# A change to a kernel

A Trainium2 kernel in Tile for eight cores. Each change is traced through the code before it is run; then its result is given, and at the end why.

## The inputs

From the reference program:

~~~python
kernel_name = 'mk_adaln_d1_jaxref_r8_c2e7fd'
_drawn_inputs = setup_float32
def setup_float32(seed: int=0):
    np.random.seed(seed)
    _w = jnp.asarray
    def _L0_attn_setup():
        import jax, jax.numpy as jnp
        import numpy as np
        B, L, C = (2, 512, 128)
        H, WIN = (16, 128)
        D = C // H
        key = jax.random.key(0)
        ks = jax.random.split(key, 9)
        s = 0.02
        return {'x': jax.random.normal(ks[0], (B, L, C), jnp.float32), 'wq': jax.random.normal(ks[1], (C, C), jnp.float32) * s, 'bq': jnp.zeros((C,), jnp.float32), 'wk': jax.random.normal(ks[2], (C, C), jnp.float32) * s, 'bk': jnp.zeros((C,), jnp.float32), 'wv': jax.random.normal(ks[3], (C, C), jnp.float32) * s, 'bv': jnp.zeros((C,), jnp.float32), 'wo': jax.random.normal(ks[4], (C, C), jnp.float32) * s, 'bo': jnp.zeros((C,), jnp.float32)}
    _L0_attn_in = _L0_attn_setup()
    def _L0_ffn_setup():
        import jax, jax.numpy as jnp
        import numpy as np
        W_SCALE = 0.02
        TOP_K = 2
        key = jax.random.key(0)
        ks = jax.random.split(key, 5)
        B, S, H, I, E = (2, 128, 128, 512, 8)
        return {'x': jax.random.normal(ks[0], (B, S, H), dtype=jnp.float32), 'gate': jax.random.normal(ks[1], (H, E), dtype=jnp.float32) * W_SCALE, 'experts_w1': jax.random.normal(ks[2], (E, H, I), dtype=jnp.float32) * W_SCALE, 'experts_w2': jax.random.normal(ks[3], (E, I, H), dtype=jnp.float32) * W_SCALE, 'experts_w3': jax.random.normal(ks[4], (E, H, I), dtype=jnp.float32) * W_SCALE}
    _L0_ffn_in = _L0_ffn_setup()
    _L0_c = _w((lambda *s: np.random.randn(*s).astype(np.float32) * 0.05)(8, 128))
    _L0_wmod = _w((lambda *s: np.random.randn(*s).astype(np.float32) * 0.05)(128, 6 * 128) * 128 ** (-0.5))
    _d = {'L0_attn_x': _L0_attn_in['x'], 'L0_attn_wq': _L0_attn_in['wq'], 'L0_attn_bq': _L0_attn_in['bq'], 'L0_attn_wk': _L0_attn_in['wk'], 'L0_attn_bk': _L0_attn_in['bk'], 'L0_attn_wv': _L0_attn_in['wv'], 'L0_attn_bv': _L0_attn_in['bv'], 'L0_attn_wo': _L0_attn_in['wo'], 'L0_attn_bo': _L0_attn_in['bo'], 'L0_ffn_gate': _L0_ffn_in['gate'], 'L0_ffn_experts_w1': _L0_ffn_in['experts_w1'], 'L0_ffn_experts_w2': _L0_ffn_in['experts_w2'], 'L0_ffn_experts_w3': _L0_ffn_in['experts_w3'], 'L0_c': _L0_c, 'L0_wmod': _L0_wmod}
    _x0 = _d['L0_attn_x']
    _d['L0_attn_x'] = jax.random.normal(jax.random.fold_in(jax.random.key(0), 1), (8, 256, 128), dtype=_x0.dtype)
    del _x0
    return _d
def setup_float32(seed=0):
    import zlib
    import numpy as np
    out = dict(_drawn_inputs(seed))
    spreads = {'L0_attn_bq': (0.0, 0.8),
     'L0_attn_bk': (0.0, 0.8),
     'L0_attn_bv': (0.0, 0.8),
     'L0_attn_bo': (0.0, 0.323)}
    factors = {'L0_attn_wq': 8.0,
     'L0_attn_wk': 8.0,
     'L0_attn_wv': 8.0,
     'L0_attn_wo': 8.0,
     'L0_ffn_gate': 8.0,
     'L0_ffn_experts_w1': 8.0,
     'L0_ffn_experts_w2': 8.0,
     'L0_ffn_experts_w3': 8.0}
    for name, (base, spread) in spreads.items():
        noise = np.random.default_rng([zlib.crc32(name.encode()), seed]).standard_normal(out[name].shape)
        drawn = base * np.exp(spread * noise) if base else spread * noise
        out[name] = jnp.asarray(drawn.astype(out[name].dtype))
    for name, factor in factors.items():
        out[name] = (out[name] * factor).astype(out[name].dtype)
    return out
def setup_inputs():
    return {k: jnp.asarray(v).astype(jnp.bfloat16) for k, v in setup_float32(0).items()}
~~~

## The kernel

This version passes the check below.

~~~python
from contextlib import ExitStack
import ml_dtypes
import numpy as np
import concourse.bass as bass
import concourse.tile as tile
from concourse import mybir
from concourse.libnrt import PhysicalAddress, get_dma_mask_from_physical, logical_to_physical_core_id
dt = mybir.dt
BF, F16, F32 = dt.bfloat16, dt.float16, dt.float32
AF = mybir.ActivationFunctionType
OP = mybir.AluOpType
SAFE = 1e-30
ALL = ("core_a", "core_b", "hbm")
def input_shard_spec():
    return {"L0_attn_x": (ALL, None, None), "L0_c": (ALL, None)}
C_ID, C_MJ, C_ON, C_MM, C_LO, C_N = 0, 128, 132, 260, 516, 772
def _consts():
    t = np.zeros((128, C_N), np.float32)
    i = np.arange(128)
    t[:, C_ID:C_ID + 128] = np.eye(128)
    for j in range(4):
        t[:, C_ON + 32 * j + 8 * j:C_ON + 32 * j + 8 * j + 8] = 1.0
        t[:, C_MJ + j] = (i % 32) // 8 == j
    t[:, C_MM:C_MM + 128] = i[:, None] <= i[None, :]
    t[:, C_MM + 128:C_MM + 256] = i[:, None] >= i[None, :]
    t[:, C_LO:C_LO + 128] = i[:, None] >= i[None, :]
    t[:, C_LO + 128:C_LO + 256] = i[:, None] <= i[None, :]
    t[64:, C_MM:C_MM + 64] = t[64:, C_MM + 192:C_MM + 256]
    t[:, C_MM:C_MM + 256] = (t[:, C_MM:C_MM + 256] - 1.0) * 1e38
    return t.astype(ml_dtypes.bfloat16)
def _counts():
    q = np.arange(256)
    r = np.concatenate([np.zeros(256), np.where(q < 128, 128 - q, q - 127)])
    return r[None].astype(ml_dtypes.bfloat16)
def kernel(tc: tile.TileContext, ins: dict, outs: list) -> None:
    nc = tc.nc
    V, S, G, T = nc.vector, nc.scalar, nc.gpsimd, nc.tensor
    out = outs[0]
    I = {k[3:]: v[:] for k, v in ins.items()}
    cdram = nc.inline_tensor(_consts(), name="ktable")
    sdram = nc.inline_tensor(np.repeat(np.eye(128, 4), 128, axis=1).astype(ml_dtypes.bfloat16), name="kselect")
    ndram = nc.inline_tensor(_counts(), name="kcounts")
    with ExitStack() as st:
        sb = st.enter_context(tc.tile_pool(name="sb", bufs=1))
        pp = st.enter_context(tc.tile_pool(name="pp", bufs=1, space=bass.MemoryType.PSUM))
        def t_(name, shape, d=F32):
            return sb.tile(shape, d, name=name)
        def bank(name, shape):
            return pp.tile(shape, F32, name=name, tag="bank", bufs=7)
        every = [t_("every%d" % t, [128, 8, 128], BF) for t in range(2)]
        okall = t_("okall", [128, 8, 1], BF)
        far = [nc.dram_tensor("far%d" % t, [8, 16, 1024], BF) for t in range(2)]
        cc = st.enter_context(tc.collective(replica_groups=[list(range(8))], shared_outs=[e[:] for e in every] + [okall[:]] + [f[:, :, :] for f in far], sems=5))
        st.enter_context(tc.manual_schedule())
        col = lambda a: a.rearrange("(k o) -> k o", o=1)
        row = lambda a: a.rearrange("(o k) -> o k", o=1)
        xi = t_("xi", [128, 2, 128], BF)
        nc.sync.dma_start(xi[:], I["attn_x"].rearrange("b (p t) c -> p (b t) c", t=2))
        ccol = t_("ccol", [128, 1], BF)
        nc.sync.dma_start(ccol[:], I["c"].rearrange("o k -> k o"))
        wmod = t_("wmod", [128, 768], BF)
        nc.sync.dma_start(wmod[:], I["wmod"])
        kt = t_("kt", [128, C_N], BF)
        nc.sync.dma_start(kt[:], cdram[:, :])
        wqkv = t_("wqkv", [128, 4, 128], BF)
        for i, n in enumerate(("wk", "wq", "wv")):
            nc.sync.dma_start(wqkv[:, i], I["attn_" + n])
        bcol = t_("bcol", [128, 2], BF)
        for i, n in enumerate(("bk", "bq")):
            nc.sync.dma_start(bcol[:, i:i + 1], col(I["attn_" + n]))
        bvrow = t_("bvrow", [1, 128], BF)
        nc.sync.dma_start(bvrow[:], row(I["attn_bv"]))
        cnt = t_("cnt", [1, 512], BF)
        nc.sync.dma_start(cnt[:], ndram[:, :])
        bocol = t_("bocol", [128, 1], BF)
        nc.sync.dma_start(bocol[:], col(I["attn_bo"]))
        nc.sync.dma_start(wqkv[:, 3], I["attn_wo"])
        xs = t_("xs", [128, 2, 128], BF)
        nc.sync.dma_start(xs[:], I["attn_x"].rearrange("b (t p) c -> p (b t) c", t=2))
        gate = t_("gate", [128, 8], BF)
        nc.sync.dma_start(gate[:], I["ffn_gate"])
        w1 = t_("w1", [128, 8, 512], BF)
        w3 = t_("w3", [128, 8, 512], BF)
        w2 = t_("w2", [128, 8, 4, 128], BF)
        for e in range(0, 8, 4):
            r, r2 = slice(e, e + 4), slice(4 - e, 8 - e)
            nc.sync.dma_start(w2[:, r2], I["ffn_experts_w2"][r2].rearrange("e (p q) h -> p e q h", q=4))
            nc.sync.dma_start(w1[:, r], I["ffn_experts_w1"][r].rearrange("e h i -> h e i"))
            nc.sync.dma_start(w3[:, r], I["ffn_experts_w3"][r].rearrange("e h i -> h e i"))
        sel = t_("sel", [128, 512], BF)
        nc.sync.dma_start(sel[:], sdram[:, :])
        warm = t_("warm", [128, 512], BF)
        V.memset(warm[:], 0.0)
        mhalf = t_("mhalf", [128, 2])
        V.memset(mhalf[:], -0.5)
        onesr = t_("onesr", [1, 256], BF)
        V.memset(onesr[:], 1.0)
        onesb = t_("onesb", [128, 128], BF)
        G.memset(onesb[:], 1.0)
        vm = t_("vm", [128, 2, 4 * 136], BF)
        G.memset(vm[:], 0.0)
        rwb = t_("rwb", [128, 128], BF)
        G.memset(rwb[:], 0.0)
        io = t_("io", [128, 8])
        G.iota(io[:], pattern=[[1, 8]], base=0, channel_multiplier=0, allow_small_or_imprecise_dtypes=True)
        pnd = pp.tile([128, 2, 256], F32, name="pnd", tag="nd", bufs=1)
        def dummy(n, w=256):
            for _ in range(n):
                T.matmul(pnd[:].rearrange("p a q -> p (a q)")[:, 0:w], lhsT=warm[:, 0:128], rhs=warm[:, 0:w], start=True, stop=True)
        dummy(13)
        def warm_up(n, dst, w=128):
            for _ in range(n):
                T.matmul(dst, lhsT=warm[:, 0:128], rhs=warm[:, 0:w], start=True, stop=True, skip_group_check=True)
        def rsqrt(mv, n):
            rs = t_("rs", [128, n])
            V.tensor_scalar(out=rs[:], in0=mv[:, 0:n, 1], scalar1=1e-5, scalar2=None, op0=OP.add)
            G.tensor_tensor(out=rs[:], in0=rs[:], in1=mhalf[:, 0:n], op=OP.pow)
            return rs
        def normed(src, mv, k, rs):
            hn = t_("hn", [128, 128], F16)
            V.tensor_scalar(out=hn[:], in0=src, scalar1=mv[:, k, 0:1], scalar2=rs[:, k:k + 1], op0=OP.subtract, op1=OP.mult)
            return hn
        sb_tile = sb.tile
        uid = [0]
        def t_(name, shape, d=F32):
            uid[0] += 1
            return sb_tile(shape, d, name="%s_%d" % (name, uid[0]))
        mv1 = t_("mv1", [128, 2, 2])
        s61 = t_("s61", [128, 2, 6])
        for t in range(2):
            V.bn_stats(s61[:, t], xi[:, t])
        c2 = t_("c2", [128, 1])
        V.tensor_scalar(out=c2[:], in0=ccol[:], scalar1=0.5, scalar2=None, op0=OP.mult)
        for t in range(2):
            V.bn_aggr(mv1[:, t], s61[:, t])
        rs1 = rsqrt(mv1, 2)
        th = t_("th", [128, 1])
        S.activation(th[:], ccol[:], AF.Tanh, scale=0.5)
        scf = t_("scf", [128, 1], F16)
        V.scalar_tensor_tensor(out=scf[:], in0=th[:], scalar=1.0, in1=c2[:], op0=OP.add, op1=OP.mult)
        pm = bank("pm", [128, 6])
        for i in range(6):
            T.matmul(pm[:, i:i + 1], lhsT=wmod[:, 128 * i:128 * i + 128], rhs=scf[:], start=True, stop=True)
        dummy(3)
        mod = t_("mod", [128, 6])
        V.tensor_copy(out=mod[:], in_=pm[:])
        hn1 = [normed(xi[:, t], mv1, t, rs1) for t in range(2)]
        V.tensor_scalar(out=mod[:, 1::3], in0=mod[:, 1::3], scalar1=1.0, scalar2=None, op0=OP.add)
        idf = t_("idf", [128, 128])
        S.copy(idf[:], kt[:, C_ID:C_ID + 128])
        mj = t_("mj", [128, 4])
        S.mul(mj[:], kt[:, C_MJ:C_MJ + 4], float(1.0 / np.sqrt(8.0)))
        bqk = t_("bqk", [128, 2])
        G.tensor_copy(out=bqk[:], in_=bcol[:])
        hT = t_("hT", [128, 256], F16)
        kT = t_("kT", [128, 256], F16)
        qm = t_("qm", [128, 4, 256], F16)
        pts = [bank("pt", [128, 128]) for t in range(2)]
        for t in range(2):
            T.matmul(pts[t][:], lhsT=hn1[t][:], rhs=kt[:, C_ID:C_ID + 128], start=True, stop=True)
        hTv = hT[:].rearrange("c (p t) -> c t p", t=2)
        V.tensor_scalar(out=hTv[:, 0], in0=pts[0][:], scalar1=mod[:, 1:2], scalar2=mod[:, 0:1], op0=OP.mult, op1=OP.add)
        S.activation(hTv[:, 1], pts[1][:], AF.Identity, scale=mod[:, 1:2], bias=mod[:, 0:1])
        ex = t_("ex", [128, 4, 4, 2, 4, 64], BF)
        rden = t_("rden", [128, 256])
        aT = t_("aT", [128, 256], F16)
        QR = [slice(64 * w, 64 * w + 64) for w in range(4)]
        def bias(w):
            tl = [bank("ps", [128, 2, 4, 64]) for g in range(4)]
            for g in range(4):
                T.matmul(tl[g][:, 1], lhsT=kt[:, C_ID:C_ID + 128],
                         rhs=kt[:, C_MM + 64 * w:C_MM + 64 * w + 64].rearrange("p (o q) -> p o q", o=1).to_broadcast([128, 4, 64]),
                         start=True, stop=False, skip_group_check=True)
            return tl
        def score(w, tl=None):
            qb = w // 2
            if w == 3:
                tl = [bank("ps", [128, 4, 64]) for _ in range(4)]
                for g in range(4):
                    pr = slice(32 * g, 32 * g + 32)
                    T.matmul(tl[g][:], lhsT=kT[pr, 128:256], rhs=qm[pr, :, QR[3]], start=True, stop=True, skip_group_check=True)
                return tl
            tl = tl or bias(w)
            for g in range(4):
                pr = slice(32 * g, 32 * g + 32)
                T.matmul(tl[g][:, 0], lhsT=kT[pr, 128 * qb:128 * qb + 128], rhs=qm[pr, :, QR[w]], start=False, stop=True,
                         skip_group_check=True)
            for g in range(4):
                pr = slice(32 * g, 32 * g + 32)
                if w == 0:
                    T.matmul(tl[g][0:64, 1], lhsT=kT[pr, 128:192], rhs=qm[pr, :, QR[0]], start=False, stop=True, skip_group_check=True,
                             tile_position=(32 * g, 0))
                    T.matmul(tl[g][64:128, 1], lhsT=kT[pr, 64:128], rhs=qm[pr, :, QR[3]], start=False, stop=True, skip_group_check=True,
                             tile_position=(32 * g, 64))
                else:
                    kb = 1 - qb
                    T.matmul(tl[g][:, 1], lhsT=kT[pr, 128 * kb:128 * kb + 128], rhs=qm[pr, :, QR[w]], start=False, stop=True,
                             skip_group_check=True)
            return tl
        def exps(w, tl):
            if w == 3:
                for g in range(4):
                    S.activation(ex[:, 3, g, 0], tl[g][:], AF.Exp)
                return
            for g in range(4):
                S.activation(ex[:, w, g], tl[g][:], AF.Exp)
        def av(qs, sl, kp, kb, qw, stop):
            n = len(qs)
            r = slice(64 * qs[0], 64 * qs[0] + 64 * n)
            for j in range(4):
                for k in range(2):
                    for g in range(4):
                        lh = vm[kp, kb, 128 * j + 32 * g:128 * j + 32 * g + 32] if k == 0 else kt[kp, C_ON + 32 * j:C_ON + 32 * j + 32]
                        T.matmul(pnd[32 * g:32 * g + 32, k, r], lhsT=lh, rhs=ex[kp, qw:qw + n, g, sl, j], start=False,
                                 stop=stop and j == 3, skip_group_check=True, tile_position=(kp.start, 32 * g))
        KA, KL, KH = slice(0, 128), slice(0, 64), slice(64, 128)
        tl1 = bias(1)
        def proj_in(i):
            p = bank("pi", [128, 256])
            T.matmul(p[:], lhsT=wqkv[:, i], rhs=hT[:], start=True, stop=True)
            return p
        def qmask(t, lo, hi):
            n = hi - lo
            V.scalar_tensor_tensor(out=qm[:, :, 128 * t + lo:128 * t + hi],
                                   in0=pq[:, 128 * t + lo:128 * t + hi].rearrange("c (o q) -> c o q", o=1).to_broadcast([128, 4, n]),
                                   scalar=bqk[:, 1:2], in1=mj[:].rearrange("c (j o) -> c j o", o=1).to_broadcast([128, 4, n]),
                                   op0=OP.add, op1=OP.mult)
        gc = t_("gc", [128, 3])
        sg2 = t_("sg2", [128, 2])
        ga2 = mod[:, 2::3]
        V.tensor_scalar(out=sg2[:], in0=ga2, scalar1=0.0, scalar2=2.0, op0=OP.is_ge, op1=OP.mult)
        V.tensor_scalar(out=sg2[:], in0=sg2[:], scalar1=1.0, scalar2=None, op0=OP.subtract)
        V.tensor_tensor(out=gc[:, 0:2], in0=ga2, in1=sg2[:], op=OP.mult)
        V.scalar_tensor_tensor(out=gc[:, 0:2], in0=gc[:, 0:2], scalar=0.25, in1=sg2[:], op0=OP.max, op1=OP.mult)
        pk = proj_in(0)
        S.activation(kT[:], pk[:], AF.Identity, bias=bqk[:, 0:1])
        pq = proj_in(1)
        qmask(0, 64, 128)
        qmask(0, 0, 64)
        qmask(1, 64, 128)
        dg = t_("dg", [128, 3, 128], F16)
        G.tensor_tensor(out=gc[:, 2:3], in0=gc[:, 0:1], in1=bocol[:], op=OP.mult)
        def diag():
            V.tensor_tensor(out=dg[:], in0=kt[:, C_ID:C_ID + 128].rearrange("p (o c) -> p o c", o=1).to_broadcast([128, 3, 128]),
                            in1=gc[:].rearrange("p (b o) -> p b o", o=1).to_broadcast([128, 3, 128]), op=OP.mult)
        def norm_a(lo, hi):
            r = slice(lo, hi)
            V.reciprocal(rden[:, r], pnd[:, 1, r])
            V.tensor_tensor(out=aT[:, r], in0=pnd[:, 0, r], in1=rden[:, r], op=OP.mult)
        def value():
            pv = pnd[:, 0].rearrange("p (b c) -> p b c", b=2)
            for kb in range(2):
                T.matmul(pv[:, kb], lhsT=hT[:, 128 * kb:128 * kb + 128], rhs=wqkv[:, 2], start=True, stop=False)
                T.matmul(pv[:, kb], lhsT=onesr[:, 0:128], rhs=bvrow[:], start=False, stop=True)
            for kb in range(2):
                V.tensor_copy(
                    out=vm[:, kb].rearrange("p (j x) -> p j x", x=136)[:, :, 0:128].rearrange("p j (g y) -> p j g y", y=32)[:, :, :, 0:8],
                    in_=pv[:, kb].rearrange("p (g j d) -> p j g d", g=4, j=4))
        exps(1, score(1, tl1))
        diag()
        value()
        qmask(1, 0, 64)
        exps(0, score(0))
        pg = bank("pg", [128, 256])
        T.matmul(pg[:], lhsT=onesb[:], rhs=dg[:, 0:2].rearrange("p a c -> p (a c)"), start=True, stop=True)
        gg = t_("gg", [128, 2, 128])
        V.tensor_copy(out=gg[:].rearrange("p a c -> p (a c)"), in_=pg[:])
        gbb = t_("gbb", [128, 128], BF)
        G.tensor_copy(out=gbb[:], in_=gg[:, 1])
        wog = t_("wog", [128, 128], F16)
        G.tensor_tensor(out=wog[:], in0=wqkv[:, 3], in1=gg[:, 0], op=OP.mult)
        gatef = t_("gatef", [128, 8])
        G.tensor_copy(out=gatef[:], in_=gate[:])
        T.matmul(pnd[:].rearrange("p a q -> p (a q)"), lhsT=onesr[:, 0:128], rhs=cnt[:], start=True, stop=False, skip_group_check=True)
        av([1], 1, KA, 1, 1, False)
        av([1], 0, KA, 0, 1, True)
        norm_a(64, 128)
        exps(2, score(2))
        w2g = t_("w2g", [128, 4, 4, 128], BF)
        def scale_w2(e, h):
            r = slice(2 * h, 2 * h + 2)
            G.tensor_tensor(out=w2g[:, e - 4, r], in0=w2[:, e, r],
                            in1=gbb[:].rearrange("p (o c) -> p o c", o=1).to_broadcast([128, 2, 128]), op=OP.mult)
        for h in range(4):
            scale_w2(4 + h // 2, h % 2)
        h2b = [t_("h2b", [128, 128], BF) for t in range(2)]
        h2f = [t_("h2f", [128, 128]) for t in range(2)]
        x2 = [t_("x2", [128, 128]) for t in range(2)]
        rwt = [t_("rwt", [128, 8]) for t in range(2)]
        def proj(t):
            py = bank("py", [128, 512])
            if t == 0:
                warm_up(1, py[:], 512)
            T.matmul(py[:, 0:128], lhsT=kt[:, C_ID:C_ID + 128], rhs=xs[:, t], start=True, stop=False)
            T.matmul(py[:, 0:128], lhsT=onesb[:], rhs=dg[:, 2], start=False, stop=False)
            T.matmul(py[:, 0:128], lhsT=aT[:, 128 * t:128 * t + 128], rhs=wog[:], start=False, stop=True)
            return py[:, 0:128]
        def resid_steps(t, py, into):
            s6 = t_("s6", [128, 6])
            V.bn_stats(s6[:], py)
            if t == 1:
                S.activation(x2[t][:], py, AF.Copy)
            yield
            mv = t_("mv", [128, 1, 2])
            V.bn_aggr(mv[:, 0], s6[:])
            yield
            into.extend([py if t == 0 else x2[t][:], mv, rsqrt(mv, 1)])
        def resid(t, py):
            into = []
            for _ in resid_steps(t, py, into):
                pass
            return into
        def norm2(t, src, mv, rs):
            hn = t_("hn", [128, 128])
            V.tensor_scalar(out=hn[:], in0=src, scalar1=mv[:, 0, 0:1], scalar2=rs[:, 0:1], op0=OP.subtract, op1=OP.mult)
            if t == 0:
                S.activation(x2[t][:], src, AF.Copy)
            return hn
        def h2_steps(t, hn):
            pt = bank("pt", [128, 512])
            if t == 0:
                warm_up(1, pt[:], 512)
            T.transpose(pt[:, 0:128], hn[:], idf[:])
            yield
            if t == 0:
                V.tensor_scalar(out=h2b[t][:], in0=pt[:, 0:128], scalar1=mod[:, 4:5], scalar2=mod[:, 3:4], op0=OP.mult, op1=OP.add)
                S.activation(h2f[t][:], pt[:, 0:128], AF.Identity, scale=mod[:, 4:5], bias=mod[:, 3:4])
            else:
                V.tensor_scalar(out=h2f[t][:], in0=pt[:, 0:128], scalar1=mod[:, 4:5], scalar2=mod[:, 3:4], op0=OP.mult, op1=OP.add)
            yield
            if t == 1:
                V.tensor_copy(out=h2b[t][:], in_=h2f[t][:])
        def h2(t, hn):
            for _ in h2_steps(t, hn):
                pass
        def route_steps(t, into):
            pl = bank("pl", [128, 8])
            mx, mi = t_("mx", [128, 8]), t_("mi", [128, 8], dt.uint32)
            dm, mif = t_("dm", [128, 1]), t_("mif", [128, 2])
            pick, sm, df = t_("pick", [128, 2, 8]), t_("sm", [128, 8]), t_("df", [128, 8])
            T.matmul(pl[:], lhsT=h2f[t][:], rhs=gatef[:], start=True, stop=True)
            yield
            V.max(mx[:], pl[:])
            yield
            V.max_index(mi[:], mx[:], pl[:])
            G.tensor_copy(out=mif[:], in_=mi[:, 0:2])
            for i in range(2):
                G.tensor_scalar(out=pick[:, i], in0=io[:], scalar1=mif[:, i:i + 1], scalar2=0.5, op0=OP.is_equal, op1=OP.mult)
            G.tensor_tensor(out=sm[:], in0=pick[:, 0], in1=pick[:, 1], op=OP.add)
            G.tensor_tensor(out=df[:], in0=pick[:, 1], in1=pick[:, 0], op=OP.subtract)
            yield
            V.tensor_tensor(out=dm[:], in0=mx[:, 1:2], in1=mx[:, 0:1], op=OP.subtract)
            into.extend([dm, sm, df])
        def route(t):
            into = []
            for _ in route_steps(t, into):
                pass
            return into
        def squash(dm, sm, df):
            S.activation(dm[:], dm[:], AF.Tanh, scale=0.5)
        def weigh(t, dm, sm, df):
            V.scalar_tensor_tensor(out=rwt[t][:], in0=df[:], scalar=dm[:], in1=sm[:], op0=OP.mult, op1=OP.add)
        res = [t_("res", [128, 128], BF) for t in range(2)]
        hid = {}
        h2r = t_("h2r", [128, 4, 128], BF)
        def rows_b(dm, sm, df):
            V.scalar_tensor_tensor(out=rwb[:, 0:4], in0=df[:, 4:8], scalar=dm[:], in1=sm[:, 4:8], op0=OP.mult, op1=OP.add)
        def rows_t():
            rwr = t_("rwr", [128, 128], BF)
            p = bank("prt", [128, 128])
            T.matmul(p[:], lhsT=rwb[:], rhs=kt[:, C_ID:C_ID + 128], start=True, stop=True)
            S.copy(rwr[:], p[:])
            return rwr
        def rows_pe(rwr):
            p = bank("prw", [128, 4, 128])
            for e in range(4):
                T.matmul(p[:, e], lhsT=sel[:, 128 * e:128 * e + 128], rhs=rwr[:], start=True, stop=True)
            return p
        def rows(p):
            V.tensor_tensor(out=h2r[:], in0=p[:], in1=h2f[1][:].rearrange("p (o c) -> p o c", o=1).to_broadcast([128, 4, 128]), op=OP.mult)
        def up_pe(t, e):
            ps = [bank("pu", [128, 4, 128]) for _ in range(2)]
            for p, w in zip(ps, (w1, w3)):
                for q in range(4):
                    T.matmul(p[:, q], lhsT=w[:, e].rearrange("h (p q) -> h q p", q=4)[:, q],
                             rhs=h2r[:, e - 4] if w is w3 and t == 1 and e >= 4 else h2b[t][:], start=True, stop=True)
            return ps
        sgs = {}
        def halves(t, e):
            return [slice(0, 2), slice(2, 4)] if t == 1 and e >= 6 else [slice(0, 4)]
        def silu(t, e, ps):
            sgs[t, e] = sb.tile([128, 4, 128], BF, name="sg", tag="sg", bufs=3)
            for r in halves(t, e):
                S.activation(sgs[t, e][:, r], ps[0][:, r], AF.Silu)
        def mult(t, e, ps):
            h = sb.tile([128, 4, 128], BF, name="hid", tag="hid", bufs=6)
            for r in halves(t, e):
                V.tensor_tensor(out=h[:, r], in0=sgs[t, e][:, r], in1=ps[1][:, r], op=OP.mult)
            hid[t, e] = h
        acc = [t_("acc", [128, 128]) for t in range(2)]
        last = {}
        def down_pe(t, e):
            if t == 1 and e >= 4:
                if e == 4:
                    last["po"] = bank("po", [128, 128])
                po = last["po"]
                for q in range(4):
                    T.matmul(po[:], lhsT=hid[t, e][:, q], rhs=w2g[:, e - 4, q], start=e == 4 and q == 0, stop=e == 7 and q == 3,
                             skip_group_check=True)
                return po
            po = bank("po", [128, 128]) if e % 2 == 0 else pp.tile([128, 128], F32, name="po", tag="nd", bufs=1)
            for q in range(4):
                T.matmul(po[:], lhsT=hid[t, e][:, q], rhs=w2[:, e, q], start=q == 0, stop=q == 3)
            return po
        def down_add(t, e, po):
            rw = rwt[t][:, e:e + 1]
            if t == 1 and e >= 4:
                if e == 7:
                    V.tensor_tensor(out=res[t][:], in0=po[:], in1=x2[t][:], op=OP.add)
                return
            if e == 0:
                S.activation(acc[t][:], po[:], AF.Copy, scale=rw)
                return
            eo = sb.tile([128, 128], F32, name="eo", tag="eo", bufs=3)
            S.activation(eo[:], po[:], AF.Copy, scale=rw)
            if t == 1 and e == 3:
                G.tensor_tensor(out=eo[:], in0=eo[:], in1=gg[:, 1], op=OP.mult)
                G.tensor_tensor(out=x2[t][:], in0=eo[:], in1=x2[t][:], op=OP.add)
                return
            G.tensor_tensor(out=acc[t][:], in0=eo[:], in1=acc[t][:], op=OP.add)
            if t == 1 and e == 2:
                total(1)
        def down(t, e):
            down_add(t, e, down_pe(t, e))
        def total(t):
            G.tensor_tensor(out=acc[t][:], in0=acc[t][:], in1=gg[:, 1], op=OP.mult)
            G.tensor_tensor(out=(res if t == 0 else x2)[t][:], in0=acc[t][:], in1=x2[t][:], op=OP.add)
        av([0], 0, KA, 0, 0, False)
        av([0], 1, KL, 1, 0, True)
        tl3 = score(3)
        exps(3, tl3)
        norm_a(0, 64)
        py0 = proj(0)
        tb = t_("tb", [1, 1])
        S.activation(tb[:], ex[0:1, 3, 3, 0, 3, 63:64], AF.Silu)
        st0 = resid(0, py0)
        av([2], 1, KA, 0, 2, False)
        av([3], 1, KH, 0, 0, False)
        av([2, 3], 0, KA, 1, 2, True)
        hn0 = norm2(0, *st0)
        V.reciprocal(rden[:, 128:192], pnd[:, 1, 128:192])
        h2(0, hn0)
        V.reciprocal(rden[:, 192:256], pnd[:, 1, 192:256])
        V.tensor_tensor(out=aT[:, 128:256], in0=pnd[:, 0, 128:256], in1=rden[:, 128:256], op=OP.mult)
        for h in range(4, 6):
            scale_w2(4 + h // 2, h % 2)
        okt = t_("okt", [128, 256], BF)
        G.tensor_scalar(out=okt[:], in0=rden[:], scalar1=SAFE, scalar2=None, op0=OP.is_ge)
        for h in range(6, 8):
            scale_w2(4 + h // 2, h % 2)
        seq = [(t, e) for t in range(2) for e in range(8)]
        incs = []
        ups = {}
        def ship(t):
            for arm in tc.SwitchCoreId([mybir.EngineType.Pool, mybir.EngineType.SP], n=256):
                rank = arm.logical % 8
                to = [logical_to_physical_core_id(arm.logical - rank + r, arm.node_id_4, trn_type="TRN2") for r in range(8)]
                pa = PhysicalAddress.from_phys(to[0], node_id=arm.node_id_4)
                cc.remote_dma(far[t][rank, :, :], res[t][:], remote_sem=cc.sems[t], pid=pa.pnc, routing_id=pa.rid,
                              dma_engine_mask=get_dma_mask_from_physical(to[rank], to[0]))
                if rank == 0:
                    cc.wait_inc(cc.sems[t], sum(bin(get_dma_mask_from_physical(c, to[0])).count("1") for c in to), acquire=[far[t][:, :, :]])
                    nc.sync.dma_start(out[:, 128 * t:128 * t + 128].rearrange("b (i j) h -> i b (j h)", i=16),
                                      far[t][:, :, :].rearrange("r i x -> i r x"))
        go = lambda it: next(it, None)
        r0, r1, st1 = [], [], []
        pos = {}
        before = {n: [n - 3] for n in range(3, 12)}
        after = {12: [9], 13: [10, 11], 15: [12]}
        adds = {n: before.get(n, []) + after.get(n, []) for n in range(16)}
        adds[3], adds[4] = [], [0, 1]
        for n, (t, e) in enumerate(seq):
            for m in before.get(n, ()):
                pos[m] = down_pe(*seq[m])
            u = up_pe(t, e)
            silu(t, e, u)
            if n == 10:
                prw = rows_pe(rwr)
            if n == 5:
                h21 = h2_steps(1, hn1)
                go(h21)
            for m in after.get(n, ()):
                pos[m] = down_pe(*seq[m])
            if n == 0:
                u0 = u
                route0 = route_steps(0, r0)
                go(route0)
            elif n == 1:
                resid1 = resid_steps(1, proj(1), st1)
                go(route0)
                mult(*seq[0], u0)
                go(resid1)
                go(route0)
                go(route0)
                go(resid1)
                mult(t, e, u)
                go(resid1)
            elif n == 2:
                mult(t, e, u)
                hn1 = norm2(1, *st1)
                squash(*r0)
                weigh(0, *r0)
            elif n == 3:
                mult(t, e, u)
            elif n == 5:
                go(h21)
                mult(t, e, u)
            elif n == 6:
                route1 = route_steps(1, r1)
                go(route1)
                go(route1)
                go(h21)
                go(route1)
                go(route1)
                mult(t, e, u)
            elif n == 7:
                squash(*r1)
                mult(t, e, u)
            elif n == 8:
                rows_b(*r1)
                weigh(1, *r1)
                mult(t, e, u)
            elif n == 10:
                rows(prw)
                mult(t, e, u)
            else:
                mult(t, e, u)
            if n == 9:
                rwr = rows_t()
            for m in adds[n]:
                down_add(*seq[m], pos[m])
            if n == 5:
                pf = bank("pf", [128, 1])
                for i in range(2):
                    T.matmul(pf[:], lhsT=okt[:, 128 * i:128 * i + 128], rhs=onesb[:, 0:1], start=i == 0, stop=i == 1)
                okc = t_("okc", [128, 1], BF)
                S.activation(okc[:], pf[:], AF.Copy)
            if n == 6:
                incs.append(cc.remote_dma_broadcast_einops(okall[:], okc[:], remote_sem=cc.sems[2], repeat="R p f -> S p R f"))
            if n == 10:
                total(0)
                ship(0)
        down(*seq[13])
        cc.wait_inc(cc.sems[2], incs[0], acquire=[okall[:]])
        pt = bank("ptot", [128, 8])
        T.matmul(pt[:], lhsT=onesb[:], rhs=okall[:].rearrange("p r f -> p (r f)"), start=True, stop=True)
        oks, tot = t_("oks", [1, 8]), t_("tot", [1, 1])
        S.activation(oks[:], pt[0:1, :], AF.Copy, accum_out=tot[:])
        bad = t_("bad", [1, 1], dt.int32)
        S.activation(bad[:], tot[:], AF.Copy, scale=-1.0, bias=float(8 * 128 * 256))
        down(*seq[14])
        down(*seq[15])
        ship(1)
        redo = nc.values_load(bad[0:1, 0:1], min_val=0, max_val=8 * 128 * 256)
        with tc.If(redo != 0):
            big = t_("big", [128, 2, 256])
            V.memset(big[:], 0.0)
            V.tensor_scalar(out=big[:, 0, 128:256], in0=kt[:, C_LO:C_LO + 128], scalar1=-1.0, scalar2=1e38, op0=OP.add, op1=OP.mult)
            V.tensor_scalar(out=big[:, 1, 0:128], in0=kt[:, C_LO + 128:C_LO + 256], scalar1=-1.0, scalar2=1e38, op0=OP.add, op1=OP.mult)
            idb = kt[:, C_ID:C_ID + 128]
            npad = t_("npad", [128, 2])
            pn = bank("pn", [128, 2])
            for b in range(2):
                T.matmul(pn[:, b:b + 1], lhsT=cnt[0:1, 256 + 128 * b:384 + 128 * b], rhs=onesr[0:1, 0:1], start=True, stop=True)
            V.tensor_copy(out=npad[:], in_=pn[:])
            for b in range(2):
                at = t_("at", [128, 128])
                for h in range(0, 16, 2):
                    g, j = divmod(h, 4)
                    pr = slice(32 * g, 32 * g + 32)
                    sc = bank("sc", [128, 2, 256])
                    for i in range(2):
                        T.matmul(sc[:, i], lhsT=qm[pr, j + i, 128 * b:128 * b + 128], rhs=kT[pr, :], start=True, stop=True)
                    ss = sb.tile([128, 2, 256], F32, name="ss", tag="ss", bufs=2)
                    V.tensor_tensor(out=ss[:], in0=sc[:], in1=big[:, b:b + 1].to_broadcast([128, 2, 256]), op=OP.add)
                    st4 = sb.tile([128, 4, 2], F32, name="st4", tag="st4", bufs=2)
                    V.tensor_reduce(out=st4[:, 0], in_=ss[:], op=OP.max, axis=mybir.AxisListType.X)
                    V.tensor_scalar(out=st4[:, 0], in0=st4[:, 0], scalar1=0.0, scalar2=-1.0, op0=OP.max, op1=OP.mult)
                    pb = sb.tile([128, 2, 256], BF, name="pb", tag="pb", bufs=2)
                    for i in range(2):
                        S.activation(pb[:, i], ss[:, i], AF.Exp, bias=st4[:, 0, i:i + 1], accum_out=st4[:, 1, i:i + 1])
                    S.activation(st4[:, 2], st4[:, 0], AF.Exp)
                    V.scalar_tensor_tensor(out=st4[:, 3], in0=st4[:, 2], scalar=npad[:, b:b + 1], in1=st4[:, 1], op0=OP.mult, op1=OP.add)
                    V.reciprocal(st4[:, 3], st4[:, 3])
                    tp = bank("tp", [128, 4, 128])
                    for i in range(4):
                        T.matmul(tp[:, i], lhsT=pb[:].rearrange("p i (k c) -> p (i k) c", k=2)[:, i], rhs=idb, start=True, stop=True)
                    pT = sb.tile([128, 4, 128], BF, name="pT", tag="pT", bufs=2)
                    V.tensor_copy(out=pT[:], in_=tp[:])
                    ov = bank("ov", [128, 2, 8])
                    for i in range(4):
                        c = 136 * (j + i // 2) + 32 * g
                        T.matmul(ov[:, i // 2], lhsT=pT[:, i], rhs=vm[:, i % 2, c:c + 8], start=i % 2 == 0, stop=i % 2 == 1)
                    V.tensor_tensor(out=at[:, 8 * h:8 * h + 16].rearrange("p (i d) -> p i d", i=2), in0=ov[:],
                                    in1=st4[:, 3].rearrange("p (i o) -> p i o", o=1).to_broadcast([128, 2, 8]), op=OP.mult)
                ta = bank("ta", [128, 128])
                T.transpose(ta[:], at[:], idf[:])
                V.tensor_copy(out=aT[:, 128 * b:128 * b + 128], in_=ta[:])
            h2w = t_("h2w", [128, 2, 128], BF)
            for t in range(2):
                hn = norm2(t, *resid(t, proj(t)))
                h2(t, hn)
                G.tensor_copy(out=h2w[:, t], in_=h2b[t][:])
                r = route(t)
                squash(*r)
                weigh(t, *r)
            rows_b(*r)
            rows(rows_pe(rows_t()))
            h2s = t_("h2s", [128, 4, 2, 128], BF)
            for e in range(4):
                G.tensor_copy(out=h2s[:, e, 0], in_=h2w[:, 0])
                G.tensor_copy(out=h2s[:, e, 1], in_=h2r[:, e])
            for e in range(8):
                sg = sb.tile([128, 4, 256], BF, name="sgw", tag="sgw", bufs=2)
                hw = sb.tile([128, 4, 256], BF, name="hidw", tag="hidw", bufs=2)
                for k in range(2):
                    ps = [bank("pw", [128, 2, 256]) for _ in range(2)]
                    for p, w in zip(ps, (w1, w3)):
                        for q in range(2):
                            T.matmul(p[:, q], lhsT=w[:, e].rearrange("h (p q) -> h q p", q=4)[:, 2 * k + q],
                                     rhs=(h2s[:, e - 4] if w is w3 and e >= 4 else h2w[:]).rearrange("p t c -> p (t c)"),
                                     start=True, stop=True)
                    S.activation(sg[:, 2 * k:2 * k + 2], ps[0][:], AF.Silu)
                    V.tensor_tensor(out=hw[:, 2 * k:2 * k + 2], in0=sg[:, 2 * k:2 * k + 2], in1=ps[1][:], op=OP.mult)
                for t in range(2):
                    hid[t, e] = hw[:, :, 128 * t:128 * t + 128]
                    down(t, e)
            total(0)
            incs = [cc.remote_dma_broadcast_einops(every[t][:], res[t][:], remote_sem=cc.sems[t + 3], repeat="R p f -> S p R f")
                    for t in range(2)]
            for t in range(2):
                cc.wait_inc(cc.sems[t + 3], incs[t], acquire=[every[t][:]])
                nc.sync.dma_start(out[:, 128 * t:128 * t + 128].rearrange("b p h -> p b h"), every[t][:])
~~~

## The check

Each version is built for the chip and then run in the instruction-level simulator with its race detector on. The run must end, and the outputs must be finite and agree with the reference within bounds. A version can fail by a data race, a semaphore race, a deadlock, NaN or inf, wrong values, a read of memory that it has not written, or a refusal by the build. The simulator fills memory that was never written with NaN and refuses most reads of bytes that still belong to an earlier tile. Tile gives a tile its slot at its first write; tiles of one tag take their slots in the order in which the code first writes them, while other ready work may be reordered; a deadlock over slots is found when the kernel is built.

## Change 1, to the kernel above

~~~diff
--- before.py
+++ after.py
@@ -318,9 +318,9 @@
             return hn
         def h2_steps(t, hn):
             pt = bank("pt", [128, 512])
+            T.transpose(pt[:, 0:128], hn[:], idf[:])
             if t == 0:
-                warm_up(1, pt[:], 512)
-            T.transpose(pt[:, 0:128], hn[:], idf[:])
+                warm_up(1, pt[:, 128:512], 384)
             yield
             if t == 0:
                 V.tensor_scalar(out=h2b[t][:], in0=pt[:, 0:128], scalar1=mod[:, 4:5], scalar2=mod[:, 3:4], op0=OP.mult, op1=OP.add)
@@ -448,15 +448,9 @@
         av([3], 1, KH, 0, 0, False)
         av([2, 3], 0, KA, 1, 2, True)
         hn0 = norm2(0, *st0)
-        V.reciprocal(rden[:, 128:192], pnd[:, 1, 128:192])
         h2(0, hn0)
-        V.reciprocal(rden[:, 192:256], pnd[:, 1, 192:256])
-        V.tensor_tensor(out=aT[:, 128:256], in0=pnd[:, 0, 128:256], in1=rden[:, 128:256], op=OP.mult)
-        for h in range(4, 6):
-            scale_w2(4 + h // 2, h % 2)
-        okt = t_("okt", [128, 256], BF)
-        G.tensor_scalar(out=okt[:], in0=rden[:], scalar1=SAFE, scalar2=None, op0=OP.is_ge)
-        for h in range(6, 8):
+        norm_a(128, 256)
+        for h in range(4, 8):
             scale_w2(4 + h // 2, h % 2)
         seq = [(t, e) for t in range(2) for e in range(8)]
         incs = []
@@ -498,13 +492,13 @@
             elif n == 1:
                 resid1 = resid_steps(1, proj(1), st1)
                 go(route0)
+                go(route0)
+                go(route0)
                 mult(*seq[0], u0)
                 go(resid1)
-                go(route0)
-                go(route0)
                 go(resid1)
-                mult(t, e, u)
                 go(resid1)
+                mult(t, e, u)
             elif n == 2:
                 mult(t, e, u)
                 hn1 = norm2(1, *st1)
@@ -512,6 +506,8 @@
                 weigh(0, *r0)
             elif n == 3:
                 mult(t, e, u)
+                okt = t_("okt", [128, 256], BF)
+                G.tensor_scalar(out=okt[:], in0=rden[:], scalar1=SAFE, scalar2=None, op0=OP.is_ge)
             elif n == 5:
                 go(h21)
                 mult(t, e, u)
~~~

### Trace

1. Hunks in order.
 - `h2_steps`: the transpose into `pt[:, 0:128]` moves ahead of the warm-up. The warm-up for t == 0 now targets `pt[:, 128:512]` with width 384. It touches one PSUM tile of tag "bank".
 - After `norm2(0, ...)`: two split reciprocals and one multiply become `norm_a(128, 256)` after `h2(0, hn0)`. It touches `rden`, `aT` and `pnd`. The four `scale_w2` calls are joined and `okt` leaves this place.
 - n == 1: the same generator advances and two `mult` calls, in another order. It touches `pl`, `mx`, `mi`, `py`, tags "hid" and "sg", and the G work of the route.
 - n == 3: `okt` is created and written here from `rden`.

2. Warm-up shape. `warm_up(1, pt[:, 128:512], 384)` issues `T.matmul(dst, lhsT=warm[:, 0:128], rhs=warm[:, 0:384], start=True, stop=True, skip_group_check=True)`. The output is [128, 384] fp32, 128 through 511 of a 512-column bank, so it ends exactly at the bank's end. `warm` is [128, 512] and memset to 0.0 long before. The operands are legal.

3. Does `start=True` now destroy the transposed values? The Trainium skill's PSUM page says that a first matmul clears the written bits of the whole 2 KiB bank on its quadrants, and not the data. The output names only columns 128:512. Columns 0:128 therefore keep `hn.T`, with their bits clear. A cleared bit matters only to a later accumulating matmul in those columns. After the warm-up come only reads of `pt[:, 0:128]` by `V.tensor_scalar` and `S.activation`. The kernel's own `pm` has the same shape of use: six starts in one bank, then a read of all six columns. This closes on the bits being cleared and not the data.

4. Can TensorE's warm-up write meet the V or S read of the same bank? The columns are disjoint, so a byte-range test alone would leave them unordered, and the PSUM page counts different columns of one bank × quadrant as a collision. Tile, however, orders any two engines on one bank within a tensor. The reads are traced after `yield`, thus after the warm-up, and wait for it. The two TensorE writes use full 128-row operands, with no different row tiles, and matmuls run in queue order. S and V both read `pt` in step two for t == 0, and that pair is traced as before. No collision follows.

5. Slot of `pt`: its first write is now the transpose instead of the warm-up. Both stand at the same place in the PE sequence, between `av` and the n == 0 `pu` tiles, so the order of first writes in tag "bank" is unchanged. The transpose waits on `hn`, whose V write is traced earlier in `norm2`. That V write needs only `py0` statistics and the G `pow`, and neither waits for `pt`. For t == 1 the path is the bare transpose, as before.

6. `norm_a(128, 256)`: `V.reciprocal(rden[:, r], pnd[:, 1, r])`, then `aT = pnd[:, 0, r] * rden`. The multiply has one PSUM input, so the limit of one tensor from PSUM holds. The last writes to these columns are `av([2], 1, ...)`, `av([3], 1, KH, ...)` and `av([2, 3], 0, ..., True)`, all traced before `norm2`. Columns 0:64 and 64:128 of `rden` came from the earlier `norm_a` calls, so all 256 columns of `rden` are written. `aT[:, 128:256]` is first read by `proj(1)` at n == 1, later in the trace.

7. Does delaying the `pnd` reads upset tag "nd"? The next "nd" tile is `po` for odd e. With `adds[4] = [0, 1]` and `before[4] = [1]`, its first write is at n == 4. The last `pnd` readers are the V operations just traced before the loop. `okt` reads `rden` in SBUF, not `pnd`, so moving it does not hold the slot. The slot becomes free without waiting on anything later.

8. `scale_w2` for h = 4, 5, 6, 7: e = 6, 6, 7, 7 with halves 0, 1, 0, 1. These are the same four blocks of `w2g`. Between them only the `okt` operation is gone.

9. `okt` at n == 3: the branch `elif n == 3` is reached once, with `rden` complete. Its reader is `T.matmul(pf[:], lhsT=okt[:, 128 * i:128 * i + 128], ...)` at n == 5, after the write in trace order; the name is bound by then. `rden` is never rewritten later, the redo branch included. The G operation has SBUF operands only. Its size and dtype are unchanged, so space does not grow. `okc` and the broadcast at n == 6 follow as before.

10. n == 1, advances counted. `route0` was advanced once at n == 0 (matmul into `pl`). The three calls now run `V.max`, then `V.max_index` with the G picks, then `dm` and `into.extend`, which fills `r0`. `resid1` advances three times: `bn_stats` and the copy to `x2[1]`; `bn_aggr`; then `rsqrt` and the extend of `st1`. At n == 2 `norm2(1, *st1)` unpacks three items, and `squash(*r0)` unpacks three. Both lists are full.

11. Queue orders at n == 1. V becomes max, max_index, dm, mult 0, bn_stats, bn_aggr, the add of `rsqrt`, mult 1. G keeps route picks and then `pow`. S keeps silu 0, silu 1, copy to `x2[1]`. PE keeps its order. V's `max_index` needs `mx` and `pl` only, and `dm` needs `mx` only, so V never waits there on G's picks. The first V operation to need G's `pow` is `norm2` at n == 2.

12. Could a slot cycle appear? Tag "bank" has 7 slots. The first writes run `pt`, `u0` twice, `pl`, `u1` twice, `py1`, which makes seven; then `u2` twice. The `u2` tiles need the slots of `pt` and `u0[0]`, or any freed sooner. `pt` is read in `h2`, `u0[0]` by silu at n == 0, `u0[1]` by mult at n == 1: all traced before n == 2. Tag "hid" still gets hid 0 and then hid 1, of 6 slots; "sg" uses two of 3. None of these releases depends on a later PE write, so no cycle closes.

13. The redo branch calls `h2(t, hn)` again and meets step 3's order with a fresh `pt`; `norm_a` is not called there. Remote sends, their semaphores and `ship` are untouched.

14. Weighing: no fault was found. The riskiest new access is the warm-up with `start=True` beside the live transpose in one bank. It closes on `warm_up(1, pt[:, 128:512], 384)` naming disjoint columns, with bits cleared but not data, and on Tile's same-bank ordering before the V and S reads. The rest is reordering whose producers all precede their readers. The forecast is a pass.

Verdict before the run: it passes the check (chance of passing: 95 in 100).

### Result

The version passed the check.

## Why change 1 passed

A near version read memory that it had not written, or went out of bounds:

~~~text
concourse.bass_interp.WorkerFailure: Worker process crashed during simulation: 1 (exit code 1), 2 (exit code 1), 3 (exit code 1), 4 (exit code 1), 5 (exit code 1), 6 (exit code 1), 7 (exit code 1), 8 (exit code 1)
Worker 1 raised RuntimeError: Attempt to read data for sbuf tensor w2g_26_388 (id: 56) accessed memory that's uninitialized
(The other workers' errors are in this exception's `raised`, and on stderr.)
~~~

From that version to this one:

~~~diff
--- before.py
+++ after.py
@@ -451,5 +451,5 @@
         h2(0, hn0)
         norm_a(128, 256)
-        for h in range(4, 6):
+        for h in range(4, 8):
             scale_w2(4 + h // 2, h % 2)
         seq = [(t, e) for t in range(2) for e in range(8)]
~~~

`down_pe` for t == 1 and e >= 4 multiplies by `w2g[:, e - 4, q]` for q = 0..3, so all four blocks of `w2g` must be written first. `scale_w2(e, h)` is their only writer and fills two of the four q rows per call.

The loop `for h in range(4)` gives e = 4, 4, 5, 5. Change 1 removes two later loops, `range(4, 6)` and `range(6, 8)`, and puts `for h in range(4, 8)` in their place. That gives e = 6, 6, 7, 7 with halves 0, 1, 0, 1, so blocks 2 and 3 are complete. These writes are traced before `seq` is consumed, and Tile makes the later matmuls wait for them.

The near version has `range(4, 6)`, which writes e = 6 only. Block 3, for e = 7, has no writer. The message names `w2g_26_388` as read while uninitialized. It does not name the reader; by the code the only reader of block 3 ahead of the redo branch is the matmul of `down(*seq[15])`, where seq[15] is (1, 7). The deciding rule comes from the check: a version can fail by a read of memory that it has not written, as the near version does here with a matmul's operand `w2g`.

The other edits hold as well: the warm-up covers columns 128:512 and clears written bits, not data (the Trainium skill's PSUM page); `okt` is written at n == 3 and read at n == 5.

The trace in hindsight. The forecast was right. Step 8 decided it: the calls give e = 6, 6, 7, 7 with halves 0, 1, 0, 1, the same four half-blocks of `w2g` (step 8 calls them blocks). It did not name their reader, `down_pe`, and step 14 ranked the warm-up as the riskiest place, while the near version's failure shows the loop bound to be a live one.

Step 5 is false in "needs only `py0` statistics and the G `pow`": `norm2(0, ...)` also reads the `py0` tile itself as `in0=src`, and that write stands earlier too, so its conclusion holds.

The pass settles, for the simulator, the transposed columns beside the warm-up, the slot order and the moved `okt`. What the chip does with the new order is not run.

To carry over. When split loops that fill a buffer are joined, list every block index and half that the new bounds write, and match them to every index that the later matmuls read.
